# A change to a kernel

A Trainium2 kernel in Tile. Each change is traced through the code before it is run; then its result is given, and at the end why.

## The inputs

The reference program's inputs, by name, type and shape:

~~~text
L0_attn_x: float32 [8, 1024, 256]
L0_attn_W_kv_down: float32 [256, 128]
L0_attn_W_k_up: float32 [128, 256]
L0_attn_W_v_up: float32 [128, 256]
L0_attn_W_q: float32 [256, 256]
L0_attn_W_q_rope: float32 [256, 32]
L0_attn_W_k_rope: float32 [128, 32]
L0_attn_W_o: float32 [256, 256]
L0_ffn_wqkv: float32 [2, 256, 1536]
L0_ffn_q_scale: float32 [2, 64]
L0_ffn_k_scale: float32 [2, 64]
L0_ffn_wo: float32 [2, 512, 256]
L0_ffn_ln_g: float32 [2, 256]
L0_ffn_ln_b: float32 [2, 256]
L0_ffn_w1: float32 [2, 256, 1364]
L0_ffn_b1: float32 [2, 1364]
L0_ffn_w2: float32 [2, 682, 256]
L0_ffn_b2: float32 [2, 256]
~~~

## The kernel

This version passes the check below. Parts that the changes do not touch are left out, as marked.

~~~python
import itertools
import math
from contextlib import ExitStack
import numpy as np
import concourse.bass as bass
import concourse.tile as tile
from concourse import mybir
from concourse._compat import with_exitstack
from concourse.masks import make_identity
F32 = mybir.dt.float32
F32R = mybir.dt.float32r
AF = mybir.ActivationFunctionType
ALU = mybir.AluOpType
AX = mybir.AxisListType
PSUM = bass.MemoryType.PSUM
P = 128
D = 256
T = 1024
NT = T // P
EPS = 1e-5
# ... lines 21 to 26 stand in the diff
SCALE = 1.0 / math.sqrt(HD + DR)
QS = -SCALE
LOW, HIGH = 1e-30, 1e10
TURN = 1e17
DEPTH, HEADS, DH, WINDOW = 2, 8, 64, 128
INNER = HEADS * DH
HID = int(D * 4 * 2 / 3)
HCH = [(i, min(P, HID - i)) for i in range(0, HID, P)]
NHC = len(HCH)
CH = 512
NCH = T // CH
class Evacuate:
    def __init__(self, nc, pattern):
        self.nc, self.pattern, self.n = nc, pattern, 0
    def __call__(self, out, in_):
# ... lines 42 to 45 left out
        else:
            self.nc.scalar.copy(out, in_)
# ... lines 48 to 75 left out
):
    nc = tc.nc
    B = x.shape[0]
    const = ctx.enter_context(tc.tile_pool(name="const", bufs=1))
    dram = ctx.enter_context(tc.tile_pool(name="dram", bufs=1, space=bass.MemoryType.DRAM))
    ident = const.tile([P, P], F32, name="ident")
    make_identity(nc, ident)
    half = const.tile([P, 16], F32, name="half")
    nc.gpsimd.memset(half, -0.5)
    x2d = [dram.tile([P, NT, D], F32, tag=f"x2d{b}", name=f"x2d{b}") for b in range(B)]
# ... lines 86 to 89 left out
    def norm_some(xt, n, dst, off, wide, tag, small, psum, evac, b):
# ... lines 91 to 99 left out
        for g in range(n // 4):
            xn = wide.tile([P, 4, D], F32, tag=tag, name=f"xn{b}_{g}")
            for i in range(4):
                t = 4 * g + i
                nc.vector.tensor_scalar(
                    xn[:, i, :], xt[:, t, :], mv[:, t, 0:1], rstd[:, t : t + 1], ALU.subtract, ALU.mult
                )
            for c in range(2):
                ps = psum.tile([P, 512], F32, tag="mm", name=f"psn{b}_{g}_{c}")
                for i in range(4):
                    nc.tensor.transpose(ps[:, i * P : (i + 1) * P], xn[:, i, c * P : (c + 1) * P], ident)
                evac(dst[:, c, off + g * 512 : off + (g + 1) * 512], ps)
    def mla(ctx: ExitStack, verdict):
        wp = ctx.enter_context(tc.tile_pool(name="w_mla", bufs=1))
        p1 = ctx.enter_context(tc.tile_pool(name="p1", bufs=1))
# ... lines 115 to 117 left out
        late = ctx.enter_context(tc.tile_pool(name="late", bufs=1))
        small = ctx.enter_context(tc.tile_pool(name="small1", bufs=2))
        pscore = ctx.enter_context(tc.tile_pool(name="pscore", bufs=2, space=PSUM))
        pacc = ctx.enter_context(tc.tile_pool(name="pacc", bufs=1, space=PSUM))
        banks = ExitStack()
        psum = banks.enter_context(tc.tile_pool(name="psum1", bufs=2, space=PSUM))
        ctx.callback(banks.close)
        shared = None
        def two_banks(name):
            pool = pscore if shared is None else next(shared)
            return pool.tile([P, 2, 512], F32, tag="sc", name=name)
        def bank(name):
            if shared is None:
                return psum.tile([P, 512], F32, tag="mm", name=name)
            return two_banks(name)[:, 0, :]
        of = (even, odd)
        on_v, on_a = Evacuate(nc, "v"), Evacuate(nc, "a")
        HALF = [slice(n * 512, (n + 1) * 512) for n in range(2)]
# ... lines 136 to 143 left out
        QUARTER = [slice(32 * n, 32 * n + 32) for n in range(4)]
        def times(out, w, rhs, start, stop):
            for four in QUARTER:
                nc.tensor.matmul(out[four], w[:, four], rhs, start=start, stop=stop)
        def flip(out, t):
            nc.tensor.transpose(out, t, ident)
        first = load_x(0)
        wkvd = wp.tile([P, 2, P], F32, name="wkvd")
        nc.scalar.dma_start(wkvd, W_kv_down.rearrange("(c p) d -> p c d", p=P))
        wqrope = wp.tile([P, 2, DR], F32, name="wqrope")
        wkrope = wp.tile([P, DR], F32, name="wkrope")
        nc.scalar.dma_start(wqrope, W_q_rope.rearrange("(c p) d -> p c d", p=P))
        nc.scalar.dma_start(wkrope, W_k_rope)
        tab = wp.tile([P, 2, T], F32, name="tab")
        nc.scalar.dma_start(tab, rope_tab)
        wqnat = wp.tile([P, 2, D], F32, name="wqnat")
        nc.sync.dma_start(wqnat, W_q.rearrange("(c p) d -> p c d", p=P))
        wknat = wp.tile([P, D], F32, name="wknat")
        nc.sync.dma_start(wknat, W_k_up)
        wv = wp.tile([P, D], F32, name="wv")
        nc.sync.dma_start(wv, W_v_up)
        wout = late.tile([P, 2, D], F32, name="wout")
        for e in range(2):
            for r in range(4):
                lo = 32 * r + HD * e
                nc.sync.dma_start(
                    wout[lo : lo + HD],
                    W_o.rearrange("(m e r p) d -> e r p m d", m=2, e=2, r=4)[e, r],
                )
        wqr = wp.tile([P, 2, P], F32, name="wqr")
        wkr = wp.tile([P, 1, P], F32, name="wkr")
        HR = DR // 2
        for dst, src, plain in ((wqr, wqrope, (1, 1, 0, 0)), (wkr, wkrope.unsqueeze(1), (1, 0, 1, 0))):
            for n, same in enumerate(plain):
# ... lines 178 to 192 stand in the diff
        class Batch:
            def __init__(self, b):
                self.b = b
                self.sums, self.q, self.k = {}, {}, {}
            def load(self):
                self.x = load_x(self.b) if self.b else first
            def statistics(self, n, part):
                b = self.b
# ... lines 201 to 219 left out
                self.found.append((shift, rstd))
            def normalise(self, n, part):
                shift, rstd = self.found[n]
                if part == 0:
                    if n == 0:
                        self.xn = []
                    self.xn.append(p1.tile([P, 4, D], F32, tag="xn", name=f"xn{self.b}_{n}", bufs=2))
# ... lines 227 to 232 left out
            def turn(self, n, c):
# ... lines 234 to 236 left out
                ps = bank(f"psn{self.b}_{n}_{c}")
                for i in range(4):
                    flip(ps[:, i * P : (i + 1) * P], self.xn[n][:, i, c * P : (c + 1) * P])
                on_a(self.xnT[:, c, HALF[n]], ps)
            def dense(self, name, ws, rhs, n, c, part):
                first, end = c == 0 and not part, c == len(ws) - 1 and part != 0
                if first:
                    self.sums[name, n] = bank(f"{name}{self.b}_{n}")
                ps = self.sums[name, n]
                cols = slice(0, 512) if part is None else slice(256 * part, 256 * part + 256)
                times(ps[:, cols], ws[c], rhs[c][:, HALF[n]][:, cols], first, end)
                return self.sums.pop((name, n)) if end else None
            def down(self, n, c, part=None):
# ... lines 250 to 252 left out
                if ps is not None:
                    on_a(self.ckvT[:, HALF[n]], ps)
            def rope_q(self, n, c, part=None):
                if n == c == 0 and not part:
                    self.rq = p1.tile([P, T], F32, tag="rq", name=f"rq{self.b}")
                ps = self.dense("psrq", [wqr[:, 0, :], wqr[:, 1, :]], self.xnc, n, c, part)
                if ps is not None:
                    nc.vector.tensor_tensor(self.rq[:, HALF[n]], ps, tab[:, 0, HALF[n]], ALU.mult)
            def rope_k(self, n, part=None):
                if n == 0 and not part:
                    self.rk = p1.tile([P, T], F32, tag="rk", name=f"rk{self.b}")
                ps = self.dense("psrk", [wkr[:, 0, :]], [self.ckvT], n, 0, part)
                if ps is not None:
                    nc.vector.tensor_tensor(self.rk[:, HALF[n]], ps, tab[:, 1, HALF[n]], ALU.mult)
            def halves(self, ps, then, *args):
                t = p1.tile([P, 2, 512], F32R, tag="halves", name=f"halves{self.b}_{then.__name__}{args}", bufs=2)
                on_a(t[:, 0], ps)
# ... lines 270 to 277 stand in the diff
                ps = self.dense(f"psq{m}_", w, self.xnc, n, c, part)
                if ps is None:
                    return
                self.halves(ps, self.place_q, m, n)
            def place_q(self, t, m, n):
                for g in (2 * m, 2 * m + 1):
                    q = of[g % 2].tile([P, 2, 512], F32, tag=f"q{g}{n}", name=f"q{self.b}_{g}_{n}")
                    for s in range(2):
                        nc.sync.dma_start(q[s : P : 2], t[64 * (g % 2) : 64 * (g % 2) + 64])
                    self.q[g, n] = q.bitcast(F32R)
            def keys(self, m, n, part=None):
                ps = self.dense(f"psk{m}_", [wknat[:, m * P : (m + 1) * P]], [self.ckvT], n, 0, part)
                if ps is None:
# ... lines 291 to 300 left out
            def value(self, g, part=None):
                self.v = vs[self.b % 2]
                if not part:
                    self.sums["psv"] = bank(f"psv{self.b}_{g}")
                ps = self.sums["psv"]
                for i in range(2) if part is None else (part,):
                    t = 2 * g + i
                    times(ps[:, i * D : (i + 1) * D], self.ckvT[:, t * P : (t + 1) * P], wv, True, True)
                if part == 0:
                    return
                on_a(
                    self.v[:, 2 * g : 2 * g + 2, : NH * VW].rearrange("p a (h d) -> p a h d", h=NH)[..., :HD],
                    ps.rearrange("p (a h d) -> p a h d", a=2, h=NH),
                )
# ... lines 315 to 326 stand in the diff
                times(ps[:, :w], self.rk[:, kb * P : (kb + 1) * P], self.rq[:, q0 : q0 + w], True, True)
                nc.scalar.activation(er, ps[:, :w], AF.Exp, scale=SCALE)
                if q0 == kb * P:
                    nc.gpsimd.affine_select(
                        out=er[:, :P], in_=er[:, :P], pattern=[[1, P]],
                        compare_op=ALU.is_ge, fill=0.0, base=0, channel_multiplier=-1,
                    )
            def squares(self, n):
                t = (self.rq, self.rk)[n]
# ... lines 336 to 338 left out
            def reach(self):
                ps = bank(f"reach{self.b}")
                for i, four in enumerate(QUARTER):
                    nc.tensor.matmul(ps[four], ones, self.sq[i // 2][:, HALF[i % 2]], start=True, stop=True)
                nc.vector.tensor_reduce(norms[:, self.b : self.b + 1], ps, AX.X, ALU.max)
            def start(self):
                b = self.b
                self.rs = small.tile([P, 2, 4, 16], F32, tag="rs", name=f"rs{b}")
                self.acc, self.onat, self.oTs, self.adds = {}, {}, {}, {}
            def scores(self, key, parts):
# ... lines 349 to 355 stand in the diff
                        for n in range(4):
# ... lines 357 to 363 stand in the diff
                for i, sc in enumerate(two):
                    pt = late.tile([P, 2, 512], F32, tag="pt", name=f"pt{self.b}_{key}_{i}", bufs=6)
                    nc.scalar.activation(pt, sc, AF.Exp, scale=SCALE)
                    pts.append(pt)
                return pts
# ... lines 369 to 376 stand in the diff
                    t = pt.rearrange("p j (s w) -> p (j s) w", w=w)
                    nc.vector.tensor_tensor(t, t, er.to_broadcast([P, 1024 // w, w]), ALU.mult)
            def values(self, parts, pts):
                lo, ended = 0, []
                for c, g, kb in parts:
                    q0, w, _ = self.block(c, kb)
                    if kb == 0:
                        self.acc[g] = pacc.tile([P, 512], F32, tag=f"acc{g % 2}", name=f"acc{self.b}_{c}_{g}")
                    for n in range(4):
                        h = 4 * g + n
                        nc.tensor.matmul(
                            self.acc[g][32 * n : 32 * n + 32, q0 - c * 512 :],
                            self.v[:, kb, h * VW : h * VW + 32], pts[n // 2][:, n % 2, lo : lo + w],
                            start=(kb == 0), stop=(kb == 4 * c + 3),
# ... lines 391 to 399 stand in the diff
                nc.vector.transpose(nat.rearrange("p b d -> p (b d)"), oT)
                r = self.rs[:, c, g]
                nc.vector.reciprocal(r, nat[:, :, HD])
                e = g % 2
                if e == 0:
                    self.onat[c, g // 2] = nat
                nc.vector.tensor_tensor(
                    self.onat[c, g // 2][:, :, HD * e : HD * e + HD], nat[:, :, :HD],
                    r.unsqueeze(2).to_broadcast([P, 16, HD]), ALU.mult,
                )
            def turn_back(self, c, g):
                if g % 2:
                    t = late.tile([P, 512], F32, tag="oT", name=f"oT{self.b}_{c}_{g}", bufs=3)
                    nc.vector.transpose(t, self.onat.pop((c, g // 2)).rearrange("p b d -> p (b d)"))
# ... lines 414 to 416 left out
            def out_add(self, t, i, c=None):
                if i == 0 and not c:
                    self.adds[t] = bank(f"psx{self.b}_{t}").rearrange("p (i d) -> p i d", i=2)
                ps = self.adds[t]
                for n in range(2) if c is None else (c,):
                    col = (t + i) % 4 * P
                    times(ps[:, i], self.oTs[t // 4, n][:, col : col + P], wout[:, n, :], n == 0, n == 1)
                if i == 1 and c != 0:
                    del self.adds[t]
                    two = slice(t, t + 2)
                    nc.vector.tensor_tensor(self.x[:, two, :], ps, self.x[:, two, :], ALU.add)
                    nc.sync.dma_start(x2d[self.b][:, two], self.x[:, two, :])
        beside = {}
        def at(step, who, name, *args):
            beside.setdefault(step, []).append((who, name, args))
        for step, who, *what in (
            (0, -1, "out_add", 6, 1, 1), (0, 0, "query", 1, 1, 0),
            (1, 0, "query", 1, 1, 1),
            (2, 0, "low"), (2, 0, "value", 2),
            (3, 0, "keys", 1, 0), (3, 1, "statistics", 1, 1),
# ... lines 437 to 466 stand in the diff
            (34, 1, "rotary", 1, 5), (34, 2, "statistics", 1, 0),
            (35, 0, "out_add", 6, 0), (35, 0, "out_add", 6, 1, 0),
        ):
            at(step, who, *what)
        batches = [Batch(b) for b in range(B)]
        def do(b, step, low=False):
            for who, name, args in beside.get(step, []):
                if (name == "low") == low and 0 <= b + who < B:
                    act = getattr(batches[b + who], name)
                    if b == B - 1 and who == 0 and name.startswith("out"):
                        held.append((act, args))
                    else:
                        act(*args)
        units = []
        for c in (1, 0):
            for g in (0, 2):
                k0 = 4 * c
                units += [[(c, i, kb)] for kb in range(k0 + 1) for i in (g, g + 1)]
                units.append([(c, g, k0 + 2), (c, g + 1, k0 + 2)])
                units += [[(c, i, k0 + 1), (c, i, k0 + 3)] for i in (g, g + 1)]
        held = []
        for b in (-2, -1):
            for step in range(len(units)):
                do(b, step, low=True)
                do(b, step)
        ALONE = 1 + max(step for step, what in beside.items() for who, name, _ in what if who == 0 and not name.startswith("out"))
        E = mybir.EngineType
        line, done, turning = [], [], []
        with tc.manual_schedule(engines={E.PE, E.DVE, E.Activation, E.Pool}):
            for b in range(B + 1):
                for step in range(len(units) if b < B else 9):
                    if b == B - 1 and step == ALONE:
                        banks.close()
                        third = banks.enter_context(tc.tile_pool(name="pscore2", bufs=1, space=PSUM))
                        shared = itertools.cycle((pscore, pscore, third))
                    if b < B:
# ... lines 503 to 512 stand in the diff
                    ended = []
                    if len(line) > 2 or b == B and line:
                        bt, unit, pts = line.pop(0)
                        ended = [(bt, e) for e in bt.values(unit, pts)]
                    if b == B and step == 0:
                        for act, args in held[2:]:
                            act(*args)
                    do(b, step)
# ... lines 521 to 530 stand in the diff
        verdict.add(ok, "turn")
    ST = CH // P
    NF = HID // P
    FULL = NF * P
    REST = HID - FULL
    def local(ctx: ExitStack, verdict):
        wa = ctx.enter_context(tc.tile_pool(name="w_att", bufs=1))
        small = ctx.enter_context(tc.tile_pool(name="small3", bufs=4))
        px = ctx.enter_context(tc.tile_pool(name="l_x", bufs=3))
        pxT = ctx.enter_context(tc.tile_pool(name="l_xT", bufs=2))
        p1 = ctx.enter_context(tc.tile_pool(name="l1", bufs=1))
        p2 = ctx.enter_context(tc.tile_pool(name="l2", bufs=2))
        QUARTER = [slice(32 * n, 32 * n + 32) for n in range(4)]
        def times(out, w, rhs, start, stop):
            for four in QUARTER:
                nc.tensor.matmul(out[four], w[:, four], rhs, start=start, stop=stop)
        ppair = [ctx.enter_context(tc.tile_pool(name="pair0", bufs=1, space=PSUM))]
        psum = ctx.enter_context(tc.tile_pool(name="psum3", bufs=3, space=PSUM))
        ppair.append(ctx.enter_context(tc.tile_pool(name="pair1", bufs=1, space=PSUM)))
        pacc = ctx.enter_context(tc.tile_pool(name="pacc3", bufs=1, space=PSUM))
# ... lines 551 to 555 left out
        for lo in (0, 64):
            nc.gpsimd.memset(rest_hid[lo + 32 : lo + 64], 1.0)
        stats = p1.tile([P, 2, B * DEPTH * NT], F32, name="stats")
        xs = [dram.tile([P, NT, D], F32, tag=f"xs{b}", name=f"xs{b}") for b in range(B)]
# ... lines 560 to 563 left out
        def load_attention(l):
# ... lines 565 to 568 left out
            for name, src in (("cos", xpos_cos), ("sin", xpos_sin)):
# ... lines 570 to 572 left out
                for i, sc_ in enumerate((q_scale, k_scale)):
# ... lines 574 to 594 left out
        def load_mlp(l):
# ... lines 596 to 616 left out
            for lo in (0, 64):
                nc.sync.dma_start(w["2"][lo : lo + REST, NF, :], w2[l, FULL:])
                nc.sync.dma_start(w["2"][lo + REST : lo + REST + 1, NF, :], b2[l].rearrange("(o e) -> o e", o=1))
# ... lines 620 to 636 left out
        def statistics(t, key):
# ... lines 638 to 647 left out
        def normalise(t, found):
            mv, rstd = found
            for i in range(ST):
                nc.vector.tensor_scalar(
                    t[:, i, :], t[:, i, :], mv[:, i, 0:1], rstd[:, i : i + 1], ALU.subtract, ALU.mult
                )
        def squares(t, key, z):
# ... lines 655 to 663 left out
        def turn(dst, off, t, key, chunks=range(2)):
            for c in chunks:
                ps = psum.tile([P, CH], F32, tag="mm", name=f"pst{key}_{c}")
                for i in range(ST):
                    nc.tensor.transpose(ps[:, i * P : (i + 1) * P], t[:, i, c * P : (c + 1) * P], ident)
                evac(dst[:, c, off : off + CH], ps)
        def stream(b, l):
# ... lines 671 to 675 left out
            if l == 0:
                found = [statistics(xs_[:, parts[0]], f"s{b}_0")]
            yield
            if l == 0:
                normalise(xs_[:, parts[0]], found[0])
                found.append(statistics(xs_[:, parts[1]], f"s{b}_1"))
# ... lines 682 to 684 left out
            for n in range(NCH):
                if l == 0 and n == ((l, b) == (0, 0)):
                    normalise(xs_[:, parts[1]], found[1])
                if (l, b) == (0, 0):
                    for c in range(2):
                        turn(xT, 1 + n * CH, xs_[:, parts[n]], f"s{b}_{l}_{n}", chunks=(c,))
# ... lines 691 to 694 left out
                squares(xs_[:, parts[n]], f"s{b}_{l}_{n}", z)
                for i in range(ST):
                    for c in range(2):
                        lo = 1 + n * CH + i * P
                        nc.sync.dma_start(
                            xT[:, c, lo : lo + P].rearrange("p (a t) -> p a t", t=32),
# ... lines 701 to 703 left out
        PLACES = 4
# ... lines 705 to 708 left out
        pairs = [pool.tile([P, 4, 2 * P], F32, name=f"pair{i}") for i, pool in enumerate(ppair)]
# ... lines 710 to 712 left out
        class Pass:
            def __init__(self, n, l, b, w, x_, xT):
                self.n, self.l, self.b, self.w, self.x_, self.xT = n, l, b, w, x_, xT
                self.y = ys[n % 3]
                self.hs, self.rot, self.vs, self.pts, self.oTs, self.done = {}, {}, {}, {}, {}, {}
# ... lines 718 to 721 left out
            def qk(self, i):
# ... lines 723 to 725 left out
                for n in range(2):
                    for c in range(2):
                        times(
# ... lines 729 to 736 left out
                for lo, hi in ((0, H), (H, 0)):
                    nc.vector.tensor_tensor(
                        t2[:, :, :, lo : lo + H], qk[:, :, :, hi : hi + H],
                        S[:, i, :, lo : lo + H].unsqueeze(2).to_broadcast([P, 2, HEADS, H]), ALU.mult,
# ... lines 741 to 749 left out
            def v(self, i):
                key = self.key(i)
                pv = psum.tile([P, INNER], F32, tag="mm", name=f"pv{key}")
                for c in range(2):
                    times(pv, self.left(i)[c], self.w["qkv"][:, c, 2 * INNER :], c == 0, c == 1)
                self.vs[i] = p1.tile([P, INNER], F32, tag="v", name=f"v{key}", bufs=6)
                evac(self.vs[i], pv)
            def transposes(self, i):
                key = self.key(i)
                r = self.rot.pop(i).rearrange("p n h d -> p n (h d)").rearrange("p n (c x d) -> p n x c d", c=4, x=4)
# ... lines 760 to 776 left out
            def scores(self, i):
                n = 2 if i + 1 < NT else 1
                at = i % PLACES
                q = qkT.rearrange("p i a n c t -> p (i a) n c t")[:, 4 * at : 4 * at + 4 * n]
                self.pts[i] = []
                for g in range(2):
                    key = f"{self.key(i)}_{g}"
                    flat = next(turns)
                    for c in range(2):
                        for j in range(2):
                            rows = slice(64 * j, 64 * j + DH)
                            for t in range(4):
                                keys = slice(32 * t, 32 * t + 32)
                                q0, q1 = 32 * t, min(32 * t + 32 + P, n * P)
                                nc.tensor.matmul(
                                    flat[keys, 2 * j + c, q0:q1].rearrange("p (b t) -> p b t", t=32),
                                    qkT[rows, at, t, 1, 2 * g + c, :],
                                    q[rows, q0 // 32 : q1 // 32, 0, 2 * g + c, :], start=True, stop=True,
# ... lines 795 to 806 left out
                    self.pts[i].append(pt)
# ... lines 808 to 814 left out
            def values(self, i):
                key, vs, pts = self.key(i), self.vs, self.pts
                blocks = [(i - 1, P)] if i else []
                blocks.append((i, 0))
                o = pacc.tile([P, 2, 2, P], F32, tag="acc", name=f"o{key}")
# ... lines 820 to 837 left out
                self.done[i] = o, s
            def divide(self, i):
                key, vs, pts, oTs = self.key(i), self.vs, self.pts, self.oTs
                o, s = self.done.pop(i)
                rs = p1.tile([P, 2, P], F32, tag="lrs", name=f"rs{key}")
                nc.vector.reciprocal(rs, s)
                if i % 2 == 0:
                    oTs[i // 2] = p2.tile([P, 4, 2 * P], F32, tag="oT", name=f"oT{key}")
                at = self.n * NT + i
                nc.vector.tensor_reduce(stats[:, 1, at : at + 1], s, AX.XY, ALU.add)
# ... lines 848 to 851 left out
                nc.vector.tensor_reduce(stats[:, 0, at : at + 1], rs, AX.XY, ALU.add)
                if i:
                    del vs[i - 1], pts[i - 1]
            def output(self, n):
                oT = self.oTs.pop(n)
                x_, y, key = self.x_, self.y, f"{self.b}_{self.l}"
                two = slice(2 * n, 2 * n + 2)
                ps = psum.tile([P, 2, D], F32, tag="mm", name=f"psw{key}_{n}")
                for i in range(2):
                    for c in range(4):
                        times(ps[:, i, :], oT[:, c, i * P : (i + 1) * P], self.w["o"][:, c, :], c == 0, c == 3)
                nc.vector.tensor_tensor(x_[:, two], ps, x_[:, two], ALU.add)
                rows = slice(2 * n * P, (2 * n + 2) * P)
                nc.sync.dma_start(y[rows, :P].rearrange("(t p) d -> p t d", p=P), x_[:, two, :P])
                rows = slice(2 * n * P + 1, (2 * n + 2) * P + 1)
                nc.sync.dma_start(y[rows, P:].rearrange("(t p) d -> p t d", p=P), x_[:, two, P:])
                m, o = divmod(2 * n + 2, ST)
                if o == 0:
                    self.hs[m - 1] = p2.tile([P, ST, D], F32, tag="h", name=f"h{key}_{m - 1}")
                    rows = slice((m - 1) * CH, m * CH)
                    nc.sync.dma_start(self.hs[m - 1], y[rows].rearrange("(t p) d -> p t d", p=P))
        passes = [(l, b) for l in range(DEPTH) for b in range(B)]
# ... lines 874 to 877 left out
        def look_at_chunk(k):
            if k < len(chunks):
                n, m = chunks[k]
                found[k] = statistics(made[n].hs[m], f"h{made[n].key(m)}")
        def norm_chunk(k):
            if k < len(chunks):
                n, m = chunks[k]
                normalise(made[n].hs[m], found.pop(k))
        ON_PE = (0, len(chunks) - 1)
        def turn_chunk(k):
            if k < len(chunks) and k not in ON_PE:
                n, m = chunks[k]
                z = zhs[k % 2]
                squares(made[n].hs.pop(m), f"h{made[n].key(m)}", z)
                ds[k] = p2.tile([P, 4 * ST, 2, 32], F32, tag="d", name=f"d{made[n].key(m)}")
                nc.sync.dma_start(ds[k].rearrange("p b c t -> p (b c t)"), z.rearrange("p a f -> p (a f)"))
        def scale_chunk(k, w):
            if k in ON_PE:
                n, m = chunks[k]
                d = p2.tile([P, 2, CH], F32, tag="d", name=f"d{made[n].key(m)}")
                t = made[n].hs.pop(m)
                for c in range(2):
                    ps = psum.tile([P, CH], F32, tag="mm", name=f"psth{k}_{c}")
                    for i in range(ST):
                        nc.tensor.transpose(ps[:, i * P : (i + 1) * P], t[:, i, c * P : (c + 1) * P], ident)
# ... lines 903 to 913 left out
        def mlp():
# ... lines 915 to 922 left out
            for k, (q, n) in enumerate(chunks):
                l, b, x_ = made[q].l, made[q].b, made[q].x_
                key = made[q].key(n)
                d = ds.pop(k)
                def up(i):
                    ps = psum.tile([P, CH], F32, tag="mm", name=f"ag{key}_{i}")
                    for c in range(2):
                        times(
# ... lines 931 to 963 left out
                for g, ps in enumerate(sums):
                    for t in range(2):
                        cols = slice((2 * g + t) * P, (2 * g + t + 1) * P)
                        for i in range(NF):
                            times(ps[:, t, :], hid[:, i, cols], w["2"][:, i, :], t == i == 0, False)
                def rest(w=w, sums=sums, l=l, b=b, n=n, x_=x_, xt=xt):
                    for t in range(2):
                        for g, ps in enumerate(sums):
                            rows = slice(64 * g, 64 * g + 64)
                            times(
                                ps[:, t, :], rest_hid[rows, t * P : (t + 1) * P], w["2"][rows, NF, :], False, t == 1
                            )
                    for g, ps in enumerate(sums):
# ... lines 977 to 980 left out
                        else:
                            rows = slice(n * CH + 2 * g * P, n * CH + (2 * g + 2) * P)
                            both = xt[:, 2 * g : 2 * g + 2]
                            nc.vector.tensor_tensor(both, x_[:, part], both, ALU.add)
                            nc.sync.dma_start(out[b, rows].rearrange("(t p) d -> p t d", p=P), both)
                rests.append(rest)
# ... lines 987 to 1002 left out
        for _ in range(3 + 2 * NCH):
# ... lines 1004 to 1006 left out
        units = mlp()
        next(units)
# ... lines 1009 to 1017 left out
        with tc.manual_schedule(engines={E.PE, E.DVE, E.Activation, E.Pool}):
            for step in range(windows + LAG):
                n, i = divmod(step, NT)
                if step < windows and i == 0:
# ... lines 1022 to 1026 left out
                    made[n] = Pass(n, l, b, w, *ready.pop(n))
                late = step < windows and n and i == 0 and b == 0
                each(step, "both", 4)
                if not late:
                    each(step, "qk", 0)
                each(step, "transposes", 1)
                if not late:
                    each(step, "v", 0)
                while held:
                    j = held.pop()
                    made[j // NT].output(j % NT // 2)
                if step >= LAG:
                    next(units, None)
# ... lines 1040 to 1046 left out
                while rests:
                    rests.pop()()
                each(step, "divide", 4)
                j = step - 6
                if 0 <= j < windows and j % 2 == 0:
                    if full and step + 1 < windows:
                        held.append(j)
                    else:
                        made[j // NT].output(j % NT // 2)
                elif 0 <= j < windows - 1 and (j + 1) % (B * NT) == 0:
                    w["o"] = load_o(passes[(j + 1) // NT][0])
                if step >= LAG - 2:
                    next(units, None)
                if late:
# ... lines 1061 to 1067 left out
                while rests:
                    rests.pop()()
# ... lines 1070 to 1076 left out
    def general_mla(ctx: ExitStack):
        wp = ctx.enter_context(tc.tile_pool(name="w_mla", bufs=1))
        xp = ctx.enter_context(tc.tile_pool(name="x_mla", bufs=2))
        p1 = ctx.enter_context(tc.tile_pool(name="p1", bufs=1))
        p2 = ctx.enter_context(tc.tile_pool(name="p2", bufs=2))
        small = ctx.enter_context(tc.tile_pool(name="small1", bufs=4))
        psum = ctx.enter_context(tc.tile_pool(name="psum1", bufs=3, space=PSUM))
# ... lines 1084 to 1104 left out
        with nc.allow_non_contiguous_dma(reason="weights, once"):
            for c in range(2):
                rows = slice(c * P, (c + 1) * P)
# ... lines 1108 to 1153 left out
        for b in range(B):
# ... lines 1155 to 1163 left out
            rq = p2.tile([P, T], F32, tag="rq", name=f"rq{b}")
            rope(rq, [wqa[:, 0, :], wqa[:, 1, :]], [wqb[:, 0, :], wqb[:, 1, :]],
                 [xnT[:, 0, :], xnT[:, 1, :]], QS, f"q{b}_")
            rk = p2.tile([P, T], F32, tag="rk", name=f"rk{b}")
# ... lines 1168 to 1179 left out
            for pr in range(NPAIR):
# ... lines 1181 to 1193 left out
                acc = psum.tile([P, NT, 2, HD], F32, tag="acc", name=f"acc{b}_{pr}", bufs=1)
                sums = small.tile([P, NT, 2], F32, tag="sums", name=f"sums{b}_{pr}")
                for qt in range(NT):
                    nk = (qt + 1) * P
                    scs = []
                    for j in range(2):
                        rows = slice(64 * j, 64 * j + KD)
# ... lines 1201 to 1207 left out
                    for j, sc in enumerate(scs):
# ... lines 1209 to 1211 left out
                        low = small.tile([P, 1], F32, tag="low", name=f"low{key}")
# ... lines 1213 to 1241 left out
            for t in range(NT):
# ... lines 1243 to 1245 left out
                oT = p2.tile([P, 2, P], F32, tag="oT", name=f"oT{b}_{t}")
# ... lines 1247 to 1302 left out
    def general_local(ctx: ExitStack):
        p1 = ctx.enter_context(tc.tile_pool(name="f1", bufs=1))
        p2 = ctx.enter_context(tc.tile_pool(name="f2", bufs=2))
        p3 = ctx.enter_context(tc.tile_pool(name="f3", bufs=3))
        small = ctx.enter_context(tc.tile_pool(name="small2", bufs=4))
        psum = ctx.enter_context(tc.tile_pool(name="psum2", bufs=3, space=PSUM))
# ... lines 1309 to 1331 left out
        def window(l, b, w, xT, before):
# ... lines 1333 to 1382 left out
            acc = psum.tile([P, HEADS, DH], F32, tag="acc", name=f"acc{key}", bufs=1)
            sums = small.tile([P, HEADS], F32, tag="wsums", name=f"sums{key}")
            for g in range(2):
                sc = psum.tile([P, 4, 2, WINDOW], F32, tag="big", name=f"sc{key}_{g}", bufs=2)
                pt = p2.tile([P, 4, 2, WINDOW], F32, tag="p", name=f"p{key}_{g}")
                for i in range(4):
                    h = 4 * g + i
                    rows = slice(64 * (h % 2), 64 * (h % 2) + DH)
# ... lines 1391 to 1394 left out
                    low = small.tile([P, 1], F32, tag="wlow", name=f"low{key}_{h}")
# ... lines 1396 to 1422 left out
        def attention(l, b, xT):
            xA = stream(f"xA{b}_{l}")
            kv = None
            for n in range(NCH):
                oT = p1.tile([P, 4, CH], F32, tag="oT", name=f"oT{b}_{l}_{n}")
# ... lines 1428 to 1553 left out
    with tc.tile_pool(name="psum_v", bufs=1, space=PSUM) as psum:
        ps = psum.tile([1, 1], F32, name="psbad")
        nc.tensor.matmul(ps, bad, column, start=True, stop=True)
        nc.vector.tensor_copy(count, ps)
    taken = nc.values_load(count[0:1, 0:1], min_val=0, max_val=P)
    with tc.If(taken > 0):
        with ExitStack() as one:
            general_mla(one)
        with ExitStack() as weights:
# ... lines 1563 to 1565 left out
            with tc.tile_pool(name="rawtables", bufs=1) as tmp:
# ... lines 1567 to 1600 left out
def _build(inputs):
# ... lines 1602 to 1604 left out
    for name, a in [(n, inputs[n]) for n in _INS] + list(_tables().items()):
        a = np.ascontiguousarray(a)
        arrays[f"in_{name}_dram"] = a
        args.append(
            nc.dram_tensor(f"in_{name}_dram", a.shape, mybir.dt.from_np(a.dtype), kind="ExternalInput").ap()
        )
    shape = arrays["in_L0_attn_x_dram"].shape
    args.append(nc.dram_tensor("out_0_dram", shape, F32, kind="ExternalOutput").ap())
# ... lines 1613 to 1620 left out
~~~

## The check

Each version is built for the chip and then run in the instruction-level simulator with its race detector on. The run must end, and the outputs must be finite and agree with the reference within bounds. A version can fail by a data race, a semaphore race, a deadlock, NaN or inf, wrong values, a read of memory that it has not written, or a refusal by the build. The simulator fills memory that was never written with NaN and refuses most reads of bytes that still belong to an earlier tile. Tile gives a tile its slot at its first write; tiles of one tag take their slots in the order in which the code first writes them, while other ready work may be reordered; a deadlock over slots is found when the kernel is built.

## Change 1, to the kernel above

~~~diff
--- before.py
+++ after.py
@@ -21,6 +21,7 @@
 MASKED = 1e30
 TOP = 3e38
 NH, HD, DR = 16, 16, 32
+INSIDE = (0, 3)
 NPAIR = NH // 2
 KD = HD + DR
 VW = HD + 1
@@ -178,15 +179,21 @@
                 for a in range(2):
                     lo = (a if same else 1 - a) * HR
                     nc.scalar.copy(dst[:, :, n * DR + a * HR : n * DR + a * HR + HR], src[:, :, lo : lo + HR])
-        minus = wp.tile([P, P], F32R, name="minus")
-        nc.scalar.mul(minus, ident, -1.0)
         vs = []
         for i in range(2):
             t = of[i].tile([P, NT, NH * VW + 32 - VW], F32, name=f"v{i}")
             nc.gpsimd.memset(t[:, :, : NH * VW].rearrange("p t (h d) -> p t h d", d=VW)[..., HD:], 1.0)
             nc.gpsimd.memset(t[:, :, NH * VW :], 1.0)
             vs.append(t)
-        ers = [late.tile([P, 1280 + 2048 * c], F32, name=f"er{c}") for c in range(2)]
+        ers = [late.tile([P, 1280 + (2048 - 512 * len(INSIDE)) * c], F32, name=f"er{c}") for c in range(2)]
+        fold = [wp.tile([P, P], F32, name=f"fold{i}") for i in range(2)]
+        for i, rows in enumerate(((0, 64), (0, 32))):
+            nc.gpsimd.memset(fold[i], 0.0)
+            for lo in rows:
+                for four in QUARTER:
+                    nc.scalar.copy(fold[i][lo : lo + 32, four], ident[lo : lo + 32, lo : lo + 32])
+        rqx = late.tile([P, 512], F32, name="rqx")
+        rkx = late.tile([P, 2, P], F32, name="rkx")
         norms = wp.tile([P, B], F32, name="norms")
         ones = wp.tile([P, 32], F32, name="ones_m")
         nc.gpsimd.memset(ones, 1.0)
@@ -270,8 +277,7 @@
                 self.pending = ps, t, then, args
             def low(self):
                 ps, t, then, args = self.pending
-                nc.tensor.matmul(ps, minus, t[:, 0], start=False, stop=True, skip_group_check=True)
-                on_a(t[:, 1], ps)
+                nc.vector.tensor_tensor(t[:, 1], ps, t[:, 0], ALU.subtract)
                 then(t.bitcast(F32), *args)
             def query(self, m, n, c, part=None):
                 w = [wqnat[:, i, m * P : (m + 1) * P] for i in range(2)]
@@ -315,12 +321,25 @@
             def block(self, c, kb):
                 q0 = max(c * 512, kb * P)
                 w = (c + 1) * 512 - q0
+                if c == 1 and kb in INSIDE:
+                    return q0, w, None
                 at = 0
-                for i in list(range(4 * c + 1)) + [4 * c + 1, 4 * c + 3, 4 * c + 2]:
+                for i in [4 * c + 1, 4 * c + 3, 4 * c + 2] + list(range(4 * c + 1)):
                     if i == kb:
                         break
-                    at += (c + 1) * 512 - max(c * 512, i * P)
+                    if c == 0 or i not in INSIDE:
+                        at += (c + 1) * 512 - max(c * 512, i * P)
                 return q0, w, ers[c][:, at : at + w]
+            def explicit(self, i):
+                t, out = (self.rq[:, HALF[1]], rqx) if i == 0 else (self.rk, rkx)
+                ps = bank(f"fold{i}_{self.b}")
+                if i == 0:
+                    times(ps, fold[0], t, True, True)
+                    on_a(out, ps)
+                    return
+                for j, kb in enumerate(INSIDE):
+                    times(ps[:, j * P : (j + 1) * P], fold[1], t[:, kb * P : (kb + 1) * P], True, True)
+                on_a(out.rearrange("p a k -> p (a k)"), ps[:, : 2 * P])
             def rotary(self, c, kb):
                 q0, w, er = self.block(c, kb)
                 ps = bank(f"psR{self.b}_{c}_{kb}")
@@ -349,7 +368,7 @@
                 two = [two_banks(f"sc{self.b}_{key}_{i}") for i in range(2)]
                 lo = 0
                 for c, g, kb in parts:
-                    q0, w, _ = self.block(c, kb)
+                    q0, w, er = self.block(c, kb)
                     k = self.k[g, kb // 4][:, kb % 4 * P : (kb % 4 + 1) * P]
                     q = self.q[g, c][:, :, q0 - c * 512 :]
                     for h in (1, 0):
@@ -357,7 +376,13 @@
                             rows = slice(32 * n, 32 * n + 32)
                             nc.tensor.matmul(
                                 two[n // 2][:, n % 2, lo : lo + w], k[rows], q[rows, h],
-                                start=(h == 1), stop=(h == 0),
+                                start=(h == 1), stop=(h == 0 and er is not None),
+                            )
+                    if er is None:
+                        for n, rows in enumerate(QUARTER):
+                            nc.tensor.matmul(
+                                two[n // 2][:, n % 2], rkx[rows, INSIDE.index(kb), :], rqx[rows],
+                                start=False, stop=True,
                             )
                     lo += w
                 pts = []
@@ -369,8 +394,10 @@
             def turned(self, parts, pts):
                 c, g, kb = parts[0]
                 _, w, er = self.block(c, kb)
+                if er is None:
+                    return
                 if len(parts) == 2 and parts[1][1] == g:
-                    er = ers[c][:, sum(512 for i in range(4 * c + 1)) :][:, :512]
+                    er = ers[c][:, :512]
                     w = 512
                 er = er.unsqueeze(1)
                 for pt in pts:
@@ -391,9 +418,7 @@
                         )
                     lo += w
                     if kb == 4 * c + 3:
-                        oT = late.tile([P, 512], F32, tag="oaT", name=f"oaT{self.b}_{c}_{g}", bufs=2)
-                        on_a(oT, self.acc.pop(g))
-                        ended.append((c, g, oT))
+                        ended.append((c, g, self.acc.pop(g)))
                 return ended
             def finished(self, c, g, oT):
                 nat = late.tile([P, 16, 32], F32, tag="onat", name=f"onat{self.b}_{c}_{g}", bufs=2)
@@ -437,30 +462,30 @@
             (4, 0, "low"), (4, 0, "keys", 1, 1), (4, 1, "normalise", 0, 0),
             (5, 0, "low"), (5, 0, "query", 0, 0, 0), (5, 1, "normalise", 0, 1),
             (6, 0, "query", 0, 0, 1), (6, 1, "normalise", 1, 0),
-            (7, 0, "low"), (7, -1, "out_add", 0, 0), (7, -1, "out_add", 0, 1),
-            (8, -1, "out_add", 2, 0), (8, -1, "out_add", 2, 1),
-            (9, 0, "value", 3),
+            (7, 0, "low"), (7, 0, "value", 3),
+            (8, -1, "out_add", 0, 0), (8, -1, "out_add", 0, 1),
+            (9, -1, "out_add", 2, 0), (9, -1, "out_add", 2, 1),
             (10, 0, "query", 1, 0, 0), (10, 1, "normalise", 1, 1),
             (11, 0, "query", 1, 0, 1), (11, 1, "turn", 0, 0),
-            (12, 0, "low"), (12, 0, "rotary", 0, 0), (12, 1, "turn", 0, 1),
-            (13, 0, "rotary", 0, 2), (13, 1, "down", 0, 0),
-            (14, 0, "rotary", 0, 3), (14, 1, "down", 0, 1),
-            (15, 0, "rotary", 0, 1), (15, 1, "turn", 1, 0),
-            (16, 1, "down", 1, 0), (16, 1, "turn", 1, 1),
-            (17, 1, "down", 1, 1), (17, 1, "rope_q", 0, 0, 0),
-            (18, 1, "rope_q", 0, 0, 1), (18, 1, "rope_q", 0, 1),
-            (19, 1, "rope_q", 1, 0), (19, 1, "rope_k", 0, 0),
-            (20, 1, "rope_k", 0, 1), (20, 1, "rope_q", 1, 1), (20, 2, "load"),
-            (21, 1, "rope_k", 1), (21, 1, "query", 0, 1, 0, 0),
-            (22, 1, "query", 0, 1, 0, 1), (22, 1, "query", 0, 1, 1), (22, 1, "squares", 0),
-            (23, 1, "low"), (23, 1, "keys", 0, 0), (23, 2, "statistics", 0, 0), (23, 1, "squares", 1),
-            (24, 1, "low"), (24, 1, "value", 0),
-            (25, 1, "value", 1),
-            (26, 1, "keys", 0, 1), (26, 2, "statistics", 0, 1),
-            (27, 1, "low"), (27, 1, "rotary", 1, 0),
-            (28, 1, "rotary", 1, 1),
+            (12, 0, "low"), (12, 0, "rotary", 0, 0),
+            (13, 0, "rotary", 0, 2), (13, 1, "turn", 0, 1),
+            (14, 0, "rotary", 0, 3), (14, 1, "down", 0, 0),
+            (15, 0, "rotary", 0, 1), (15, 1, "down", 0, 1),
+            (16, 1, "turn", 1, 0), (16, 1, "turn", 1, 1),
+            (17, 1, "down", 1, 0), (17, 1, "rope_q", 0, 0, 0),
+            (18, 1, "down", 1, 1), (18, 1, "rope_q", 0, 0, 1),
+            (19, 1, "rope_q", 0, 1),
+            (20, 1, "rope_q", 1, 0), (20, 2, "load"),
+            (21, 1, "rope_k", 0), (21, 1, "rope_q", 1, 1),
+            (22, 1, "rope_k", 1), (22, 1, "query", 0, 1, 0), (22, 1, "squares", 0),
+            (23, 1, "query", 0, 1, 1), (23, 2, "statistics", 0, 0),
+            (24, 1, "low"), (24, 1, "keys", 0, 0), (24, 1, "squares", 1),
+            (25, 1, "low"), (25, 1, "value", 0),
+            (26, 1, "value", 1), (26, 2, "statistics", 0, 1),
+            (27, 1, "keys", 0, 1),
+            (28, 1, "low"), (28, 1, "rotary", 1, 1),
             (29, 1, "rotary", 1, 2), (29, 1, "rotary", 1, 7),
-            (30, 1, "rotary", 1, 3),
+            (30, 1, "explicit", 0), (30, 1, "explicit", 1),
             (31, 1, "rotary", 1, 6), (31, 0, "out_add", 4, 0),
             (32, 0, "out_add", 4, 1), (32, 1, "reach"),
             (33, 1, "rotary", 1, 4),
@@ -503,10 +528,14 @@
                         if step == 0:
                             batches[b].start()
                         line.append((batches[b], units[step], batches[b].scores(step, units[step])))
-                    do(b, step, low=True)
+                    if done:
+                        bt, (c, g, oT) = done.pop(0)
+                        bt.finished(c, g, oT)
+                        turning.append((bt, (c, g)))
                     if len(line) > 1 or b == B:
                         for bt, unit, pts in line[-2 : -1] if b < B else line[-1:] if step == 0 else []:
                             bt.turned(unit, pts)
+                    do(b, step, low=True)
                     if b == B and step == 0:
                         for act, args in held[:2]:
                             act(*args)
@@ -521,10 +550,6 @@
                     if turning:
                         bt, e = turning.pop(0)
                         bt.turn_back(*e)
-                    if done:
-                        bt, e = done.pop(0)
-                        bt.finished(*e)
-                        turning.append((bt, e[:2]))
                     done += ended
         ok = small.tile([P, B], F32, tag="okr", name="okr", bufs=1)
         nc.vector.tensor_scalar(ok, norms, math.log(TURN) / SCALE, None, ALU.is_le)
~~~

### Trace

1. The hunks in order.
   - `INSIDE = (0, 3)` is new.
   - `minus` goes. `er1` shrinks by 1024 floats. `fold0`, `fold1`, `rqx` [P,512] and `rkx` [P,2,P] arrive.
   - `low` becomes a VectorE subtract.
   - `block` reorders the `ers` offsets and returns None for c=1, kb 0 and 3. `explicit` is new.
   - `scores` adds four matmuls from `rkx`/`rqx` to the score banks, and `turned` skips None.
   - `values` hands over the PSUM `acc` tile, and the SBUF copy `oaT` goes.
   - The step table is rearranged. `finished` moves to the head of a step, and `low` moves after `turned`.

2. Offsets in `ers`. For c=1 the widths are 512 for kb 0 to 4, then 384, 256 and 128, which is 3328 in all. Without kb 0 and 3 that is 2304 = 1280 + 1024, the new shape. Order 5, 7, 6, 1, 2, 4 gives 0, 384, 512, 768, 1280, 1792, ending at 2304. The pair unit takes `ers[c][:, :512]`, which is kb 5 (384) then kb 7 (128), matching its parts. For c=0 the order 1, 3, 2, 0 ends at 1280.

3. Fold values. `plain` is (1,1,0,0) for q and (1,0,1,0) for k. The four-block product sum therefore equals (rq0+rq2)·(rk0+rk1), if `tab` follows the same block pattern; its contents are not printed. `rows` (0,64) and (0,32) select exactly those blocks, and the four column quarters replicate the sum into each 32-row quadrant. `memset` precedes the diagonal copies, and both are tile accesses that Tile orders.

4. Are the added score matmuls legal? The stationary operand is `rkx[rows, j, :]`, K=32, M=128. The moving operand is `rqx[rows]`, N=512, one bank. Row tile n writes bank `two[n//2][:, n%2]`, its own bank, so no two row tiles share one. The h=0 matmul has `stop=False` when `er is None`, and the new one has `start=False, stop=True`. The bits set by h=1 make it add. Width is 512 with `lo` 0, since those units hold one part.

5. Who writes `rqx` and `rkx` before the first `scores`? `explicit` is at step 30 with who=1, so the b=-1 prologue runs it for batch 0. Its inputs are finished at step 21 (`rope_q` 1,1 and `rope_k` 0). For later batches the last reader of the old contents is a c=1 unit, at most unit 25, before step 30. `explicit(1)` starts two groups in one bank; the Trainium skill's PSUM page says a start clears bits, not data, so the first 128 columns survive.

6. `low`: `nc.vector.tensor_tensor(t[:, 1], ps, t[:, 0], ALU.subtract)` has one PSUM input and one SBUF input, so the limit of one PSUM tensor input holds. It replaces ps + (-I)·t0, the same value.

7. `acc` slots: `acc{g % 2}`, bufs=1, now freed by `finished`. Group g ends in step s and `finished` runs at the head of s+1; group g+1 ends in s+1 and finishes in s+2. The next group's kb 0 is valued in s+2 for acc0 and s+3 for acc1, after those reads. The transpose reads 4-byte PSUM data on VectorE. No cycle appears here.

8. `mm` banks, two slots. Step 11: a pending query plus `turn`, two. Step 15: `down` held plus `rotary`, two. Step 17: `down` 1,0 and `rope_q`, two. Step 18: `down` 1,1 frees one. Step 21: `rope_q` held plus `rope_k`, two. Step 22: `rope_k` frees its bank before `query` needs one for longer. Step 31: `rotary` is done, then `out_add` 4 is held; step 32 ends it before `reach`. Never three.

9. Moved producers. `down` 0 begins at step 14 after `turn` 0,1 at 13; `down` 1 at 17 after 16; `rope_k` 1 at 22 after `down` 1,1 at 18. `value` 3 at step 7 precedes kb 6, whose unit 10 is valued at step 12. `rotary` 1,1 at step 28 follows the last `turned` of c=1 at step 26. The hidden pool depths do not need to grow for these, as the placements of queries and keys come no earlier.

10. Moved `out_add` entries with who=-1. Before: `(7, -1, "out_add", 0, ...)` and `(8, -1, "out_add", 2, ...)`. After: steps 8 and 9. For an ordinary next batch b, steps run 0 to 35, so step 9 comes. What of the last batch? Its who=-1 work falls in b = B, and the loop line is `for step in range(len(units) if b < B else 9):`, which no hunk touches. For b = B the steps are 0 to 8.

11. Run that tail. Step 0 runs `held` and `out_add` 6,1,1. Step 8 runs `out_add` 0,0 and 0,1, which stores `x2d[B-1][:, 0:2]`. Step 9 is never visited, so `out_add(2, 0)` and `out_add(2, 1)` of batch B-1 are never called. `held` cannot supply them: it collects only who == 0 during b = B-1, that is `out_add` 4 and the start of 6. After the loop the diff shows `done += ended` and then `ok = small.tile(...)`, with no leftover pass.

12. Consequence. The only printed store is `nc.sync.dma_start(x2d[self.b][:, two], self.x[:, two, :])`, with `two = slice(t, t + 2)`. For b = B-1 it covers t = 6, 4 and 0. Blocks 2 and 3, 256 rows of the last batch, are never stored in `x2d`. `local` takes the MLA result for every block; its loading lines (671 to 675) are left out, but `statistics(xs_[:, parts[0]], ...)` covers blocks 0 to 3 at `l == 0`. Those DRAM bytes hold the simulator's NaN fill. Could the fallback under `taken > 0` hide it? It runs only after `local` has already taken in those bytes.

13. Weighing. Arithmetic, offsets, banks and slots close. The lost `out_add` 2 of the last batch is certain on every schedule. The first thing met should be the load of `x2d` blocks 2 and 3 that no instruction wrote; NaN in the statistics that follow is the same fault seen one step later. The forecast is a failure by a read of never-written memory, with NaN as the second reading.

Verdict before the run: it reads memory that it has not written, or goes out of bounds (chance of passing: 4 in 100).

### Result

The version produced NaN or inf.

~~~text
NonfiniteError: x2d7_74 has 65536 nan elements, 50%
~~~

## Trying a fix

Steps 10 to 12 of the trace found it. `x2d7` is likely the last batch's tensor; 65536 NaN elements are its blocks 2 and 3 (2 × 128 × 256), and 50% fits a four-block load. The tail must reach step 9.

~~~diff
--- before.py
+++ after.py
@@ -520,5 +520,5 @@
         with tc.manual_schedule(engines={E.PE, E.DVE, E.Activation, E.Pool}):
             for b in range(B + 1):
-                for step in range(len(units) if b < B else 9):
+                for step in range(len(units) if b < B else 10):
                     if b == B - 1 and step == ALONE:
                         banks.close()
~~~

With ten tail steps, step 9 calls both halves of `out_add` 2 for the last batch, so blocks 2 and 3 are stored. By then `line`, `done` and `turning` are empty, and the two calls take one more two-bank tile from `shared` after `out_add` 0 released its own. Ordinary batches are unchanged. The remaining risk is a fault the NaN hid: a race on the PSUM `acc` tiles, or wrong values from the folded rotary scores. Chance of passing: 85 in 100.

The patched version passed the check.

The pass confirms the ten-step tail and, in the simulator, removes the doubts that the forecast raised about the `acc` tiles and the folded scores; the patched version was not run on a chip. The patch cures the fault: the missing adds and store of the last batch are now issued. It adds one step to the drain and gives up no part of the change. No other table entry with who = -1 lies beyond step 9.

## Why change 1 failed

The deciding rule comes from the code: the drain pass must visit every step that holds an entry for the previous batch. The check enforces it here because unwritten memory is NaN. Before the change the latest such entry stood at step 8, the last that `else 9` visits. A chip would be harmed too: the residual sum never reaches DRAM and later layers take whatever bytes lie there (not run).

The trace in hindsight. The trace found the cause; the failure was reported in the form that step 13 ranked second. Steps 10 and 11 decided it, by running the table against the 9-step tail, and step 12 counted the 256 rows.

Step 13 is false in "a failure by a read of never-written memory, with NaN as the second reading": the message is a NaN count on `x2d7_74` itself, with no refused read before it. The place that the step names first, the load of `x2d`, fits the tensor in the message; only its NaN reading, "NaN in the statistics that follow", looks one step too late.

Step 11 places `done += ended` after the loop; by its indentation it is the last line of the loop body, which changes nothing here. Step 12 rested on left-out lines for the load of blocks 0 to 3 and for `local` running before the fallback; the 50% supports the first.

To carry over. When a step table is rearranged in a software pipeline, compare the latest step of each entry for the previous batch with the length of the drain loop after the last batch, and list the stores that would be skipped there.
